# Reordering of the layer-1 layer-norm steps among the Gram-Schmidt steps in the VectorE window loop

A Trainium2 kernel in raw Bass, reviewed for correctness before it was run.

## The reference

~~~python
import numpy as np
import jax
import jax.numpy as jnp
def _softmax(x, axis=-1):
    return jax.nn.softmax(x, axis=axis)
def _gelu(x):
    return jax.nn.gelu(x, approximate=True)
def _silu(x):
    return jax.nn.silu(x)
def _sigmoid(x):
    return jax.nn.sigmoid(x)
def _layernorm(x, axis=-1, eps=1e-05):
    m = jnp.mean(x, axis=axis, keepdims=True)
    v = jnp.var(x, axis=axis, keepdims=True)
    return (x - m) / jnp.sqrt(v + eps)
def _scatter_add(tgt, idx, src, axis=0):
    return tgt.at[idx].add(src)
def _segment_sum(src, seg, n):
    return jax.ops.segment_sum(src, seg, n)
kernel_name = 'mk_cond_seq_d4_seqx_r8_a7887d'
def setup_inputs(seed: int=0):
    np.random.seed(seed)
    _w = jnp.asarray
    def _rec_inputs():
        import jax
        import jax.numpy as jnp
        _rk = jax.random.key(seed)
        x = -7.109e-05 + 0.9999 * jax.random.normal(jax.random.fold_in(_rk, 1), (128, 32, 128), jnp.float32)
        _lenS = 32 - jax.random.randint(jax.random.fold_in(_rk, 7), (128,), 0, max(1, 32 // 4) + 1, jnp.int32)
        _lenS2 = 32 - jax.random.randint(jax.random.fold_in(_rk, 8), (128,), 0, max(1, 32 // 4) + 1, jnp.int32)
        condB_theta = jax.random.uniform(jax.random.fold_in(_rk, 11), (128,), jnp.float32, 0.0, 0.983423)
        condB_phi = jax.random.uniform(jax.random.fold_in(_rk, 12), (128,), jnp.float32, 0.0, 0.961312)
        itok_B_0_7 = jax.random.randint(jax.random.fold_in(_rk, 13), (128,), 0, 8, jnp.int32)
        itok_B_0_15 = jax.random.randint(jax.random.fold_in(_rk, 14), (128,), 0, 16, jnp.int32)
        condB_safetyscore = -0.927215 + 0.920279 * jax.random.normal(jax.random.fold_in(_rk, 15), (128,), jnp.float32)
        return (x, condB_theta, condB_phi, itok_B_0_7, itok_B_0_15, condB_safetyscore)
    x, condB_theta, condB_phi, itok_B_0_7, itok_B_0_15, condB_safetyscore = _rec_inputs()
    def _L0_cond_setup():
        import jax, jax.numpy as jnp
        import numpy as np
        key = jax.random.key(seed)
        k1, k2, k3 = jax.random.split(key, 3)
        B, N, D = (16, 512, 128)
        embeddings = jax.random.normal(k1, (B, N, D), dtype=jnp.float32)
        theta = jax.random.uniform(k2, (B,), dtype=jnp.float32)
        phi = jax.random.uniform(k3, (B,), dtype=jnp.float32)
        return {'embeddings': embeddings, 'theta': theta, 'phi': phi}
    _L0_cond_all = _L0_cond_setup()
    _L0_cond_in = {k: v for k, v in _L0_cond_all.items() if k in ()}
    del _L0_cond_all
    def _L1_cond_setup():
        import jax, jax.numpy as jnp
        import numpy as np
        E, H, I = (8, 128, 512)
        B, S = (4, 128)
        LN_EPS = 1e-12
        key = jax.random.key(seed)
        ks = jax.random.split(key, 8)
        x = jax.random.normal(ks[0], (B, S, H), dtype=jnp.float32)
        expert_idx = jax.random.randint(ks[1], (B,), 0, E, dtype=jnp.int64)
        Wi = jax.random.normal(ks[2], (E, H, I), dtype=jnp.float32) * 0.02
        bi = jnp.zeros((E, I), dtype=jnp.float32)
        Wo = jax.random.normal(ks[3], (E, I, H), dtype=jnp.float32) * 0.02
        bo = jnp.zeros((E, H), dtype=jnp.float32)
        gamma = jnp.ones((E, H), dtype=jnp.float32)
        beta = jnp.zeros((E, H), dtype=jnp.float32)
        return {'input_tensor': x, 'expert_idx': expert_idx, 'Wi': Wi, 'bi': bi, 'Wo': Wo, 'bo': bo, 'gamma': gamma, 'beta': beta}
    _L1_cond_all = _L1_cond_setup()
    _L1_cond_in = {k: v for k, v in _L1_cond_all.items() if k in ('Wi', 'bi', 'Wo', 'bo', 'gamma', 'beta')}
    del _L1_cond_all
    def _L2_cond_setup():
        import jax, jax.numpy as jnp
        import numpy as np
        B, S, D = (32, 128, 128)
        A = 32
        E = 16
        LN_EPS = 1e-05
        key = jax.random.key(seed)
        ks = jax.random.split(key, 10)
        s = lambda fan_in: 1.0 / np.sqrt(fan_in)
        return {'hidden_states': jax.random.normal(ks[0], (B, S, D), dtype=jnp.float32), 'domain_id': jax.random.randint(ks[1], (B,), 0, E, dtype=jnp.int64), 'down_W': jax.random.uniform(ks[2], (A, D), jnp.float32, -s(D), s(D)), 'down_b': jax.random.uniform(ks[3], (A,), jnp.float32, -s(D), s(D)), 'up_W': jax.random.uniform(ks[4], (D, A), jnp.float32, -s(A), s(A)), 'up_b': jax.random.uniform(ks[5], (D,), jnp.float32, -s(A), s(A)), 'expert_W': jax.random.uniform(ks[6], (E, A, A), jnp.float32, -s(A), s(A)), 'expert_b': jax.random.uniform(ks[7], (E, A), jnp.float32, -s(A), s(A)), 'domain_emb': jax.random.normal(ks[8], (E, A), dtype=jnp.float32), 'ln_gamma': jnp.ones((D,), jnp.float32), 'ln_beta': jnp.zeros((D,), jnp.float32)}
    _L2_cond_all = _L2_cond_setup()
    _L2_cond_in = {k: v for k, v in _L2_cond_all.items() if k in ('down_W', 'down_b', 'up_W', 'up_b', 'expert_W', 'expert_b', 'domain_emb', 'ln_gamma', 'ln_beta')}
    del _L2_cond_all
    def _L3_cond_setup():
        import jax, jax.numpy as jnp
        import numpy as np
        TEMPERATURE = 1.0
        ACT_THRESHOLD = 0.1
        MAX_ACT = 1.0
        SAFETY_KNOB = 1.0
        EPS = 1e-08
        def gram_schmidt(X):
            r = X.shape[1]
            Q = X
            for i in range(r):
                q = Q[:, i]
                q = q / (jnp.linalg.norm(q) + EPS)
                Q = Q.at[:, i].set(q)
                coeffs = q @ Q[:, i + 1:]
                Q = Q.at[:, i + 1:].add(-jnp.outer(q, coeffs))
            return Q
        key = jax.random.key(seed)
        ks = jax.random.split(key, 8)
        B, S, D, R = (8, 512, 128, 32)
        init_std = 0.02
        return {'hidden_states': jax.random.normal(ks[0], (B, S, D), jnp.float32), 'safety_score': jax.random.normal(ks[1], (B,), jnp.float32), 'U': jax.random.normal(ks[2], (D, R), jnp.float32) * init_std, 'V': jax.random.normal(ks[3], (D, R), jnp.float32) * init_std, 'safety_bias': jnp.zeros((D,), jnp.float32), 'gate_w1': jax.random.normal(ks[4], (D // 4, D), jnp.float32) * (1.0 / np.sqrt(D)), 'gate_b1': jnp.zeros((D // 4,), jnp.float32), 'gate_w2': jax.random.normal(ks[5], (1, D // 4), jnp.float32) * (1.0 / np.sqrt(D // 4)), 'gate_b2': jnp.zeros((1,), jnp.float32), 'resp_w': jax.random.normal(ks[6], (D, R), jnp.float32) * (1.0 / np.sqrt(R)), 'resp_b': jnp.zeros((D,), jnp.float32)}
    _L3_cond_all = _L3_cond_setup()
    _L3_cond_in = {k: v for k, v in _L3_cond_all.items() if k in ('U', 'V', 'safety_bias', 'gate_w1', 'gate_b1', 'gate_w2', 'gate_b2', 'resp_w', 'resp_b')}
    del _L3_cond_all
    return {'x': x, 'condB_theta': condB_theta, 'condB_phi': condB_phi, 'itok_B_0_7': itok_B_0_7, 'itok_B_0_15': itok_B_0_15, 'condB_safetyscore': condB_safetyscore, 'L1_cond_Wi': _L1_cond_in['Wi'], 'L1_cond_bi': _L1_cond_in['bi'], 'L1_cond_Wo': _L1_cond_in['Wo'], 'L1_cond_bo': _L1_cond_in['bo'], 'L1_cond_gamma': _L1_cond_in['gamma'], 'L1_cond_beta': _L1_cond_in['beta'], 'L2_cond_down_W': _L2_cond_in['down_W'], 'L2_cond_down_b': _L2_cond_in['down_b'], 'L2_cond_up_W': _L2_cond_in['up_W'], 'L2_cond_up_b': _L2_cond_in['up_b'], 'L2_cond_expert_W': _L2_cond_in['expert_W'], 'L2_cond_expert_b': _L2_cond_in['expert_b'], 'L2_cond_domain_emb': _L2_cond_in['domain_emb'], 'L2_cond_ln_gamma': _L2_cond_in['ln_gamma'], 'L2_cond_ln_beta': _L2_cond_in['ln_beta'], 'L3_cond_U': _L3_cond_in['U'], 'L3_cond_V': _L3_cond_in['V'], 'L3_cond_safety_bias': _L3_cond_in['safety_bias'], 'L3_cond_gate_w1': _L3_cond_in['gate_w1'], 'L3_cond_gate_b1': _L3_cond_in['gate_b1'], 'L3_cond_gate_w2': _L3_cond_in['gate_w2'], 'L3_cond_gate_b2': _L3_cond_in['gate_b2'], 'L3_cond_resp_w': _L3_cond_in['resp_w'], 'L3_cond_resp_b': _L3_cond_in['resp_b']}
def reference(x, condB_theta, condB_phi, itok_B_0_7, itok_B_0_15, condB_safetyscore, L1_cond_Wi, L1_cond_bi, L1_cond_Wo, L1_cond_bo, L1_cond_gamma, L1_cond_beta, L2_cond_down_W, L2_cond_down_b, L2_cond_up_W, L2_cond_up_b, L2_cond_expert_W, L2_cond_expert_b, L2_cond_domain_emb, L2_cond_ln_gamma, L2_cond_ln_beta, L3_cond_U, L3_cond_V, L3_cond_safety_bias, L3_cond_gate_w1, L3_cond_gate_b1, L3_cond_gate_w2, L3_cond_gate_b2, L3_cond_resp_w, L3_cond_resp_b):
    import jax
    import jax.numpy as jnp
    def _L0_cond_ref(embeddings, theta, phi):
        import jax, jax.numpy as jnp
        import numpy as np
        B, N, D = embeddings.shape
        e = embeddings.reshape(B, N, D // 4, 4)
        ct = jnp.cos(theta)[:, None, None]
        st = jnp.sin(theta)[:, None, None]
        cp = jnp.cos(phi)[:, None, None]
        sp = jnp.sin(phi)[:, None, None]
        x0, x1, x2, x3 = (e[..., 0], e[..., 1], e[..., 2], e[..., 3])
        out = jnp.stack([x0 * ct + x1 * st, -x0 * st + x1 * ct, x2 * cp + x3 * sp, -x2 * sp + x3 * cp], axis=-1)
        return out.reshape(B, N, D)
    def _L1_cond_ref(input_tensor, expert_idx, Wi, bi, Wo, bo, gamma, beta):
        import jax, jax.numpy as jnp
        import numpy as np
        E, H, I = (8, 128, 512)
        B, S = (4, 128)
        LN_EPS = 1e-12
        Wi_b = Wi[expert_idx]
        bi_b = bi[expert_idx]
        Wo_b = Wo[expert_idx]
        bo_b = bo[expert_idx]
        g_b = gamma[expert_idx]
        be_b = beta[expert_idx]
        h = jax.nn.gelu(jnp.einsum('bsh,bhi->bsi', input_tensor, Wi_b) + bi_b[:, None, :], approximate=False)
        o = jnp.einsum('bsi,bih->bsh', h, Wo_b) + bo_b[:, None, :]
        r = o + input_tensor
        mu = jnp.mean(r, axis=-1, keepdims=True)
        var = jnp.mean(jnp.square(r - mu), axis=-1, keepdims=True)
        y = (r - mu) * jax.lax.rsqrt(var + LN_EPS)
        return y * g_b[:, None, :] + be_b[:, None, :]
    def _L2_cond_ref(hidden_states, domain_id, down_W, down_b, up_W, up_b, expert_W, expert_b, domain_emb, ln_gamma, ln_beta):
        import jax, jax.numpy as jnp
        import numpy as np
        B, S, D = (32, 128, 128)
        A = 32
        E = 16
        LN_EPS = 1e-05
        residual = hidden_states
        hidden = jnp.einsum('bsd,ad->bsa', hidden_states, down_W) + down_b
        hidden = jax.nn.gelu(hidden, approximate=False)
        valid = (domain_id >= 0) & (domain_id < E)
        idx = jnp.clip(domain_id, 0, E - 1)
        Wsel = expert_W[idx]
        bsel = expert_b[idx]
        expert_out = jnp.einsum('bsa,boa->bso', hidden, Wsel) + bsel[:, None, :]
        domain_output = jnp.where(valid[:, None, None], expert_out, hidden)
        hidden = domain_output + domain_emb[idx][:, None, :]
        hidden = jnp.einsum('bsa,da->bsd', hidden, up_W) + up_b
        x = hidden + residual
        mu = jnp.mean(x, axis=-1, keepdims=True)
        var = jnp.mean(jnp.square(x - mu), axis=-1, keepdims=True)
        return (x - mu) * jax.lax.rsqrt(var + LN_EPS) * ln_gamma + ln_beta
    def _L3_cond_ref(hidden_states, safety_score, U, V, safety_bias, gate_w1, gate_b1, gate_w2, gate_b2, resp_w, resp_b):
        import jax, jax.numpy as jnp
        import numpy as np
        TEMPERATURE = 1.0
        ACT_THRESHOLD = 0.1
        MAX_ACT = 1.0
        SAFETY_KNOB = 1.0
        EPS = 1e-08
        def gram_schmidt(X):
            r = X.shape[1]
            Q = X
            for i in range(r):
                q = Q[:, i]
                q = q / (jnp.linalg.norm(q) + EPS)
                Q = Q.at[:, i].set(q)
                coeffs = q @ Q[:, i + 1:]
                Q = Q.at[:, i + 1:].add(-jnp.outer(q, coeffs))
            return Q
        R = resp_w.shape[1]
        U_o = gram_schmidt(U)
        V_o = gram_schmidt(V)
        basis = U_o @ V_o.T
        pooled = hidden_states.mean(axis=1)
        h1 = jax.nn.relu(pooled @ gate_w1.T + gate_b1)
        base_act = jax.nn.sigmoid(h1 @ gate_w2.T + gate_b2)
        mod = jax.nn.sigmoid(safety_score[:, None] / TEMPERATURE)
        knob = jnp.clip(jnp.asarray(SAFETY_KNOB, hidden_states.dtype), ACT_THRESHOLD, MAX_ACT)
        strength = (base_act * mod * knob)[:, None, :]
        proj = hidden_states @ basis
        feats = proj @ basis.T[:, :R]
        response = feats @ resp_w.T + resp_b + safety_bias
        return hidden_states + strength * response
    x = _L0_cond_ref(x, condB_theta, condB_phi)
    x = _L1_cond_ref(x, itok_B_0_7, L1_cond_Wi, L1_cond_bi, L1_cond_Wo, L1_cond_bo, L1_cond_gamma, L1_cond_beta)
    x = _L2_cond_ref(x, itok_B_0_15, L2_cond_down_W, L2_cond_down_b, L2_cond_up_W, L2_cond_up_b, L2_cond_expert_W, L2_cond_expert_b, L2_cond_domain_emb, L2_cond_ln_gamma, L2_cond_ln_beta)
    x = _L3_cond_ref(x, condB_safetyscore, L3_cond_U, L3_cond_V, L3_cond_safety_bias, L3_cond_gate_w1, L3_cond_gate_b1, L3_cond_gate_w2, L3_cond_gate_b2, L3_cond_resp_w, L3_cond_resp_b)
    return x
_drawn_inputs = setup_inputs
def setup_inputs(seed=0):
    import zlib
    import numpy as np
    out = dict(_drawn_inputs(seed))
    spreads = {'L1_cond_bi': (0.0, 0.377),
     'L1_cond_bo': (0.0, 0.1),
     'L1_cond_gamma': (1.0, 0.2),
     'L1_cond_beta': (0.0, 0.1),
     'L2_cond_ln_gamma': (1.0, 0.2),
     'L2_cond_ln_beta': (0.0, 0.1),
     'L3_cond_safety_bias': (0.0, 0.426),
     'L3_cond_gate_b1': (0.0, 0.8),
     'L3_cond_resp_b': (0.0, 0.472)}
    factors = {'L2_cond_down_b': 6.085,
     'L3_cond_V': 8.0,
     'L3_cond_gate_w1': 4.847,
     'L3_cond_gate_w2': 3.833}
    for name, (base, spread) in spreads.items():
        noise = np.random.default_rng([zlib.crc32(name.encode()), seed]).standard_normal(out[name].shape)
        drawn = base * np.exp(spread * noise) if base else spread * noise
        out[name] = jnp.asarray(drawn.astype(out[name].dtype))
    for name, factor in factors.items():
        out[name] = (out[name] * factor).astype(out[name].dtype)
    return out
~~~

## The kernel before

This version passed the check below.

Parts that the change does not touch are left out, as marked.

~~~python
import concourse.bass as bass
from concourse import mybir
from contextlib import ExitStack
def cond_seq_program(nc, x, expert1_col, expert1_row, expert2_col, expert2_row, angles, l1_w, l1_vec,
                     dom_w, rows, ln_rows, const_f, tokmask, params, param_at, out):
    f32, bf16, i32 = mybir.dt.float32, mybir.dt.bfloat16, mybir.dt.int32
    ALU, ACT, AX = mybir.AluOpType, mybir.ActivationFunctionType, mybir.AxisListType
    B, S, D = x.shape
    E1 = l1_w.shape[2]
    E3 = 3 * E1
    IC = l1_w.shape[3] // D
    A = param_at["down_wt"][2]
    E2 = dom_w.shape[0]
    R = param_at["gate_w1t"][2]
    Q = 4
    W = (B + E1 * (Q - 1)) // Q
    NSLOT = W * Q
    WP = -(-W // 4) * 4
    NP = 128
    SC = 8
    NX = S // SC
    PS = 3
    NPERM = (S + PS - 1) // PS
    NK = 4
    NY = 4
    GPQ = 4
    NQ = B * S // (NP * GPQ)
    TQ = NP * GPQ
    TWO_PI_HI, TWO_PI_LO = 6.28125, 0.0019353071795864769
    MAGIC = float(3 * 2 ** 22)
    EPS1, EPS2, EPS3 = 1e-12, 1e-5, 1e-8
    KNOB = min(max(1.0, 0.1), 1.0)
    c_at, c_n = {}, 0
# ... lines 34 to 38 left out
    with ctx:
        def sb(name, shape, dt=f32):
            return ctx.enter_context(nc.sbuf_tensor(name, shape, dt))
        def sem(name):
            return ctx.enter_context(nc.semaphore(name))
# ... lines 44 to 84 left out
        hT = sb("hT", [D, 2, IC * NP])
        bst, mv = sb("bst", [NP, 6]), sb("mv", [NP, 2, 2])
        ve, rstd = sb("ve", [NP, 2]), sb("rstd", [NP, 2])
        yg = sb("yg", [NP, D])
        y1 = sb("y1", [NP, NY, D])
        mhalf = sb("mhalf", [NP, GPQ])
        phalf = sb("phalf", [NP, 1])
        Z, Zp, Zs = sb("Z", [2 * A, 2 * A]), sb("Zp", [2 * A, 2 * A]), sb("Zs", [2 * A, 2 * A])
        gsv = sb("gsv", [2 * A, 8])
        dG = sb("dG", [B, A * A])
        dW = sb("dW", [NP, B // Q, Q, A])
# ... lines 96 to 110 left out
        M = sb("M", [D, D])
# ... lines 112 to 123 left out
        bk = [ctx.enter_context(nc.psum_tensor(f"bank{i}", [128, 512], f32)) for i in range(8)]
        names = """ld_const ld_ids ld_ang ld_mask ld_prm ld_wi ld_wo ld_vec ld_rows ld_ids2 ids_f oh1_done oh1r_done oh2r_done
            cnt_done wcount_a wcount_done start_mm start_done end_done ohw_a ohw_done rank_mm rank_done
            base_mm base_done place_done placed_done pl_mm pl_done ew_mm ew_done row_mm row_done bi_mm bi_done
            ang_a ang_b ang_c ang_d ang_e trig_done nst_done rot_a rot_done perm_mm perm_act perm_dve
            wi_staged mm1_done gelu_done mm2_done oh16_done bo24_done bst_done mv_done ve_done rstd_done yg_done y1_done
            half_done junk_done gram_mm z_done piv_done zs_done gpow_done t0_done gadd_done grec_done t_done
            diag_done dpow_done dadd_done drec_done ts_done post_pe post_cp e2f_a e2f_done e2g_done
            dG_done dwd_done dW_zero dW_done bias_mm bias_done eobd_zero zeros_done xp_done x1T_done down_done hid_done
# ... lines 133 to 143 left out
        x1_dram = nc.dram_tensor("layer1_out", ((B + NSLOT) * S, D), f32, kind="Internal").ap()
        dw_dram = nc.dram_tensor("dw_by_batch", (B, A * A), f32, kind="Internal").ap()
        block = ctx.enter_context(nc.Block())
        H = [[bk[0], bk[1]], [bk[2], bk[3]]]
        OT = [bk[4], bk[5], bk[6]]
# ... lines 149 to 157 left out
        SLOTS = W + 4
        POST = A + 1
# ... lines 160 to 166 left out
        def _(sp):
# ... lines 168 to 173 left out
            ld(sp, bank[:, 1, :, :], l1_w[:, 1], "ld_wo")
            ld(sp, vec[:, :, :, :], l1_vec.partition_broadcast(NP), "ld_vec")
            ld(sp, e2c_i[:, :], expert2_col, "ld_ids2")
            ld(sp, e2r_i[:, :], expert2_row.partition_broadcast(E2), "ld_ids2")
# ... lines 178 to 196 left out
        def _(pool):
# ... lines 198 to 205 left out
            for w in range(SLOTS):
                if w < A:
                    pool.wait_ge(s["piv_done"], w + 1)
                    pool.tensor_tensor(gsv[:, 0:1], Zp[:, w:w + 1], phalf[0:2 * A, :], ALU.pow)\
                        .then_inc(s["gpow_done"], 1)
                v = w - 3
                if 0 <= v < W:
                    pool.wait_ge(s["y1_done"], v + 1)
                    pool.indirect_dma_start(x1_dram, bass.IndirectOffsetOnAxis(row_i[:, v:v + 1], 0),
                                            y1[:, v % NY, :], None).then_inc(s[f"y1_stored_{v % NY}"], 16)
                v = w - 2
                if 0 <= v < W:
# ... lines 218 to 223 left out
                if w == 2:
                    pool.wait_ge(s["e2g_done"], 1)
                    pool.indirect_dma_start(dG[:, :], None, dom_w,
                                            bass.IndirectOffsetOnAxis(e2g_i[:, 0:1], 0)).then_inc(s["dG_done"], 16)
                if w == POST - 1:
                    pool.wait_ge(s["diag_done"], 1)
                    pool.tensor_tensor(gsv[:, 6:7], gsv[:, 5:6], phalf[0:2 * A, :], ALU.pow).then_inc(s["dpow_done"], 1)
            g2 = lnr[:, 0, :].rearrange("p (o d) -> p o d", o=1).broadcast_to([NP, GPQ, D])
            b2 = lnr[:, 1, :].rearrange("p (o d) -> p o d", o=1).broadcast_to([NP, GPQ, D])
            pool.wait_ge(s["ld_rows"], 16 * 2)
            for i in range(NQ + 1):
                if i < NQ:
                    p = i % 2
                    pool.wait_ge(s["mv2_done"], i + 1)
                    after(pool, "y2_done", i - 1)
                    pool.tensor_scalar(ln2s[:, p, 0, :], mv2[:, p, :, 1], EPS2, None, ALU.add).then_inc(s["ve2_done"], 1)
                    pool.tensor_scalar(ln2s[:, p, 2, :], mv2[:, p, :, 0], -1.0, None, ALU.mult).then_inc(s["nmean2_done"], 1)
                    pool.wait_ge(s["ve2_done"], i + 1)
                    pool.tensor_tensor(ln2s[:, p, 1, :], ln2s[:, p, 0, :], mhalf[:, :], ALU.pow).then_inc(s["rstd2_done"], 1)
                    pool.wait_ge(s["nmean2_done"], i + 1)
                    pool.wait_ge(s["rstd2_done"], i + 1)
                    pool.tensor_tensor(ln2s[:, p, 3, :], ln2s[:, p, 2, :], ln2s[:, p, 1, :], ALU.mult).then_inc(s["nmr2_done"], 1)
                if i >= 1:
                    k, p = i - 1, (i - 1) % 2
                    pool.wait_ge(s["y2_done"], k + 1)
                    after(pool, "o_done", k - NK + 1)
                    v = x2k[:, k % NK, :].rearrange("p (g d) -> p g d", g=GPQ)
                    pool.tensor_tensor(v, y2[:, p, :].rearrange("p (g d) -> p g d", g=GPQ), g2, ALU.mult).then_inc(s["x2k_a"], 1)
                    pool.wait_ge(s["x2k_a"], k + 1)
                    pool.tensor_tensor(v, v, b2, ALU.add).then_inc(s["x2k_done"], 1)
        quad = xr[:, :, :].rearrange("b s (k r) -> b s k r", r=4)
        quad_in = xb[:, :, :].rearrange("b s (k r) -> b s k r", r=4)
        @block.scalar
        def _(act):
# ... lines 258 to 307 left out
            for w in range(SLOTS):
# ... lines 309 to 312 left out
                if w < W:
                    after(act, "mm2_done", w - 1)
                    for c in range(IC):
                        if c % 2 == 0:
# ... lines 317 to 327 left out
                               scale=1.0 / S).then_inc(s["h1_done"], 1)
            def gate_tanh(k):
                act.wait_ge(s["st_mm"], k + 1)
                after(act, "sig_done", k)
                act.activation(stg[:, 0, :], bk[7][:, 64:64 + GPQ], ACT.Tanh, bias=hb2[:, :], scale=0.5)\
                   .then_inc(s["tanh_done"], 1)
            def x1_T(i):
                act.wait_ge(s["xp_done"], i + 1)
                after(act, "down_done", i - 1)
                act.activation(x1T[:, i % 2, :], bk[6][:, :], ACT.Copy).then_inc(s["x1T_done"], 1)
            def hidden(i):
                act.wait_ge(s["down_done"], i + 1)
                after(act, "eo_mm", i - 1)
                act.activation(hid[:, i % 2, :], bk[0][:, 0:GPQ * S], ACT.Gelu, bias=db4[:, :]).then_inc(s["hid_done"], 1)
            x1_T(0)
            hidden(0)
            x1_T(1)
            for i in range(NQ + 4):
                if 0 <= i - 4:
                    gate_tanh(i - 4)
                if i + 1 < NQ:
                    hidden(i + 1)
                if i + 2 < NQ:
                    x1_T(i + 2)
                if 1 <= i <= NQ:
                    k, p = i - 1, (i - 1) % 2
                    act.wait_ge(s["nmr2_done"], k + 1)
                    act.wait_ge(s["r2_done"], k + 1)
                    after(act, "y2T_done", k - 1)
                    after(act, "x2k_a", k - 1)
                    for g in range(GPQ):
                        last = act.activation(y2[:, p, g * D:(g + 1) * D], r2[:, p, g * D:(g + 1) * D], ACT.Identity,
                                              scale=ln2s[:, p, 1, g:g + 1], bias=ln2s[:, p, 3, g:g + 1])
                    last.then_inc(s["y2_done"], 1)
                if 0 <= i - 2 < NQ:
                    k, p = i - 2, i % 2
                    act.wait_ge(s["y2T_done"], k + 1)
                    after(act, "z_done3", k - 1)
                    after(act, "pool_done", k - 1)
                    act.activation(x2T[:, p, :], bk[4][:, :], ACT.Identity, scale=lnc[:, 0:1], bias=lnc[:, 1:2])\
                       .then_inc(s["x2T_done"], 1)
                if 0 <= i - 3 < NQ:
                    gate_h1(i - 3)
        @block.vector
        def _(dve):
            def split3(k, full, rest, parts):
                dve.tensor_copy(parts[:, 0, :], full).then_inc(s["rsp_a"], 1)
                dve.wait_ge(s["rsp_a"], k + 1)
                dve.tensor_tensor(rest[:, 0, :], full, parts[:, 0, :], ALU.subtract).then_inc(s["rsp_b"], 1)
                dve.wait_ge(s["rsp_b"], k + 1)
                dve.tensor_copy(parts[:, 1, :], rest[:, 0, :]).then_inc(s["rsp_c"], 1)
                dve.wait_ge(s["rsp_c"], k + 1)
                dve.tensor_tensor(rest[:, 1, :], rest[:, 0, :], parts[:, 1, :], ALU.subtract).then_inc(s["rsp_d"], 1)
                dve.wait_ge(s["rsp_d"], k + 1)
                dve.tensor_copy(parts[:, 2, :], rest[:, 1, :]).then_inc(s["rsp_done"], 1)
            dve.wait_ge(s["ld_ang"], 16)
            dve.tensor_scalar(ang[:, 2:4], ang[:, 0:2], 1.0 / (TWO_PI_HI + TWO_PI_LO), MAGIC, ALU.mult, ALU.add)\
               .then_inc(s["ang_a"], 1)
            dve.wait_ge(s["ang_a"], 1)
            dve.tensor_scalar(ang[:, 8:10], ang[:, 2:4], -MAGIC, None, ALU.add).then_inc(s["ang_b"], 1)
            dve.wait_ge(s["ang_b"], 1)
            dve.scalar_tensor_tensor(ang[:, 2:4], ang[:, 8:10], -TWO_PI_HI, ang[:, 0:2], ALU.mult, ALU.add)\
               .then_inc(s["ang_c"], 1)
            dve.wait_ge(s["ang_c"], 1)
            dve.scalar_tensor_tensor(ang[:, 4:6], ang[:, 8:10], -TWO_PI_LO, ang[:, 2:4], ALU.mult, ALU.add)\
               .then_inc(s["ang_d"], 1)
            dve.wait_ge(s["ang_d"], 1)
            dve.scalar_tensor_tensor(ang[:, 2:4], ang[:, 4:6], -1.0, ang[:, 4:6], ALU.mult, ALU.min).then_inc(s["ang_d"], 1)
            dve.wait_ge(s["ang_d"], 2)
            dve.tensor_scalar(ang[:, 6:8], ang[:, 2:4], float(3.14159265358979 / 2), None, ALU.add).then_inc(s["ang_e"], 1)
            dve.wait_ge(s["ld_ids"], 32)
            dve.tensor_copy(e1c[:, :], e1c_i[:, :])
            dve.tensor_copy(e1r[:, :], e1r_i[:, :]).then_inc(s["ids_f"], 1)
            dve.wait_ge(s["ld_const"], 16)
            dve.wait_ge(s["ids_f"], 1)
            dve.tensor_scalar(oh1r[:, :], e1r[:, :], const("part3", E3), None, ALU.is_equal).then_inc(s["oh1r_done"], 1)
            dve.tensor_scalar(oh1[:, :], const("expert"), e1c[:, :], None, ALU.is_equal).then_inc(s["oh1_done"], 1)
            dve.wait_ge(s["oh1r_done"], 1)
            dve.reduce_sum(cnt[:, 0:1], oh1r[:, :], axis=AX.X).then_inc(s["cnt_done"], 1)
            dve.wait_ge(s["cnt_done"], 1)
            dve.tensor_scalar(cnt[:, 3:4], cnt[:, 0:1], 1.0 / Q, (Q - 1) / Q - (Q - 1) / (2 * Q), ALU.mult, ALU.add)\
               .then_inc(s["wcount_a"], 1)
            dve.wait_ge(s["wcount_a"], 1)
            dve.tensor_scalar(cnt[:, 1:2], cnt[:, 3:4], MAGIC, -MAGIC, ALU.add, ALU.add).then_inc(s["wcount_done"], 1)
            dve.wait_ge(s["rank_mm"], 1)
            dve.tensor_tensor_reduce(out=rank[:, 0:E1], in0=bk[5][:, 0:E1], in1=oh1[:, :], scale=1.0, scalar=0.0,
                                     op0=ALU.mult, op1=ALU.add, accum_out=ang[:, 0:1]).then_inc(s["rank_done"], 1)
            dve.wait_ge(s["start_mm"], 1)
            dve.tensor_copy(cnt[:, 2:3], bk[4][0:E3, 500:501])
            dve.tensor_scalar(start4[:, :], bk[4][0:E3, 500:501], float(Q), None, ALU.mult).then_inc(s["start_done"], 1)
            dve.wait_ge(s["start_done"], 1)
            dve.tensor_tensor(cnt[:, 3:4], cnt[:, 2:3], cnt[:, 1:2], ALU.add).then_inc(s["end_done"], 1)
            dve.wait_ge(s["base_mm"], 1)
            dve.wait_ge(s["rank_done"], 1)
            dve.tensor_copy(ang[:, 1:2], bk[6][:, 0:1]).then_inc(s["base_done"], 1)
            dve.wait_ge(s["base_done"], 1)
            dve.tensor_scalar(place[:, :], const("slots"), ang[:, 0:1], ang[:, 1:2], ALU.subtract, ALU.is_equal)\
               .then_inc(s["place_done"], 1)
            dve.wait_ge(s["place_done"], 1)
            dve.scalar_tensor_tensor(placed[:, :], const("slots"), const("fromend"), place[:, :], ALU.add, ALU.mult)\
               .then_inc(s["placed_done"], 1)
            dve.tensor_scalar(ohw[:, 0, :], const("windows", E3), cnt[:, 2:3], None, ALU.is_ge)
            dve.wait_ge(s["end_done"], 1)
            dve.tensor_scalar(ohw[:, 1, :], const("windows", E3), cnt[:, 3:4], None, ALU.is_lt).then_inc(s["ohw_a"], 1)
            dve.wait_ge(s["ohw_a"], 1)
            dve.tensor_tensor(ohw[:, 0, :], ohw[:, 0, :], ohw[:, 1, :], ALU.mult).then_inc(s["ohw_done"], 1)
            dve.wait_ge(s["trig_done"], 1)
            dve.tensor_scalar(ang[:, 6:8], ang[:, 8:10], -1.0, None, ALU.mult).then_inc(s["nst_done"], 1)
            dve.wait_ge(s["nst_done"], 1)
            def perm_copy(k):
                dve.wait_ge(s["perm_mm"], k + 1)
                m = min(PS, S - k * PS)
                dve.tensor_copy(xT[:, :, k * PS:k * PS + m, :],
                                bk[k % 4][:, 0:m * NSLOT].rearrange("p (s w q) -> p w s q", s=m, q=Q)).then_inc(s["perm_dve"], 1)
            for k in range(NX):
                dve.wait_ge(s["rot_a"], k + 1)
                r = slice(k * SC, (k + 1) * SC)
                for o, i_, c in ((0, 1, 8), (1, 0, 6), (2, 3, 9), (3, 2, 7)):
                    last = dve.scalar_tensor_tensor(quad[:, r, :, o], quad_in[:, r, :, i_], ang[:, c:c + 1],
                                                    quad[:, r, :, o], ALU.mult, ALU.add)
                last.then_inc(s["rot_done"], 1)
                if k == 1:
                    dve.wait_ge(s["ew_mm"], 1)
                    dve.tensor_copy(ew_i[:, :], bk[5][0:1, 0:WP]).then_inc(s["ew_done"], 1)
                if k == 3:
                    dve.wait_ge(s["pl_mm"], 1)
                    dve.tensor_copy(pl_row[:, :], bk[6][0:1, 256:256 + NSLOT]).then_inc(s["pl_done"], 1)
            for k in range(1, NPERM, 2):
                perm_copy(k)
                if k == 3:
                    dve.wait_ge(s["gram_mm"], 1)
                    dve.tensor_copy(Z[:, 0:A], bk[7][0:2 * A, 0:A])
                    dve.tensor_copy(Z[:, A:2 * A], const("eye32", 2 * A)).then_inc(s["z_done"], 1)
                if k == 5:
                    dve.tensor_copy(oh16[:, :], ohw[:, 0, :]).then_inc(s["oh16_done"], 1)
                    split3(0, param("l1_bo"), bo_rest, bo3)
                    dve.wait_ge(s["rsp_done"], 1)
                    dve.tensor_scalar(bo24[:, 0, :], bo3[:, 0, :], const("third", E3)[:, 0:1], None, ALU.mult)\
                       .then_inc(s["bo24_done"], 1)
                    for k in (1, 2):
                        dve.wait_ge(s["bo24_done"], k)
                        dve.scalar_tensor_tensor(bo24[:, k, :], bo3[:, k, :], const("third", E3)[:, k:k + 1],
                                                 bo24[:, k - 1, :], ALU.mult, ALU.add).then_inc(s["bo24_done"], 1)
                if k == 9:
                    dve.wait_ge(s["row_mm"], 1)
                    dve.tensor_tensor(row_i[:, :], bk[6][:, 0:W], const("rowbase"), ALU.add)\
                       .then_inc(s["row_done"], 1)
            dve.wait_ge(s["ew_done"], 1)
            dve_load, dve_expert = expert_regs(dve, "dve")
            keep, rot = [0] * A, [(k + 1) % A for k in range(A)]
            def of_expert(w, k):
                return vec[:, bass.ds(dve_expert(w), 1), k, :].rearrange("p o d -> p (o d)")
            for w in range(SLOTS):
                j, v, u = w, w - 2, w - 3
                gs = j < A
                if gs:
                    dve.wait_ge(s["z_done"], j + 1)
                    dve.stream_shuffle(Zp[:, :], Z[:, :], keep).then_inc(s["piv_done"], 1)
                if gs:
                    dve.stream_shuffle(Zs[:, :], Z[:, :], rot).then_inc(s["zs_done"], 1)
                if 0 <= u < W:
                    dve.wait_ge(s["rstd_done"], u + 1)
                    dve.scalar_tensor_tensor(y1[:, u % NY, :], yg[:, :], rstd[:, u % 2:u % 2 + 1], of_expert(u, 1),
                                             ALU.mult, ALU.add).then_inc(s["y1_done"], 1)
                if 0 <= v < W:
                    dve_load(v)
                    dve.wait_ge(s["mm2_done"], v + 1)
                    dve.bn_stats(bst[:, :], OT[v % 3][:, 0:NP]).then_inc(s["bst_done"], 1)
                if gs:
                    dve.wait_ge(s["zs_done"], j + 1)
                    a0 = c_at["lastrow"][0]
                    dve.tensor_tensor(gsv[:, 1:2], Zs[:, j:j + 1], cst[0:2 * A, a0 + j:a0 + j + 1], ALU.mult)\
                       .then_inc(s["t0_done"], 1)
                if 0 <= v < W:
                    dve.wait_ge(s["bst_done"], v + 1)
                    dve.bn_aggr(mv[:, v % 2, :], bst[:, :]).then_inc(s["mv_done"], 1)
                if gs:
                    dve.wait_ge(s["gpow_done"], j + 1)
                    dve.tensor_scalar(gsv[:, 2:3], gsv[:, 0:1], EPS3, None, ALU.add).then_inc(s["gadd_done"], 1)
                if v == 0:
                    dve.wait_ge(s["ld_vec"], 16)
                if 0 <= v < W:
                    dve.wait_ge(s["mv_done"], v + 1)
                    dve.scalar_tensor_tensor(yg[:, :], OT[v % 3][:, 0:NP], mv[:, v % 2, 0:1], of_expert(v, 0),
                                             ALU.subtract, ALU.mult).then_inc(s["yg_done"], 1)
                if gs:
                    dve.wait_ge(s["gadd_done"], j + 1)
                    dve.reciprocal(gsv[:, 3:4], gsv[:, 2:3]).then_inc(s["grec_done"], 1)
                if 0 <= v < W:
                    dve.tensor_scalar(ve[:, v % 2:v % 2 + 1], mv[:, v % 2, 1:2], EPS1, None, ALU.add)\
                       .then_inc(s["ve_done"], 1)
                if gs:
                    dve.wait_ge(s["grec_done"], j + 1)
                    dve.tensor_scalar(gsv[:, 4:5], gsv[:, 1:2], gsv[:, 3:4], gsv[:, 3:4], ALU.mult, ALU.mult)\
                       .then_inc(s["t_done"], 1)
                if gs:
                    dve.wait_ge(s["t_done"], j + 1)
                    dve.scalar_tensor_tensor(Z[:, :], Zp[:, :], gsv[:, 4:5], Zs[:, :], ALU.mult, ALU.add)\
                       .then_inc(s["z_done"], 1)
                if w == 1:
                    dve.wait_ge(s["ld_ids2"], 32)
                    dve.tensor_copy(e2f[:, :], e2c_i[:, :])
                    dve.tensor_copy(e2r[:, :], e2r_i[:, :]).then_inc(s["e2f_a"], 1)
                    dve.wait_ge(s["e2f_a"], 1)
                    dve.tensor_scalar(e2f[:, :], e2f[:, :], 1.0, 0.0, ALU.add, ALU.max)
                    dve.tensor_scalar(e2r[:, :], e2r[:, :], 1.0, 0.0, ALU.add, ALU.max).then_inc(s["e2f_done"], 1)
                    dve.wait_ge(s["e2f_done"], 1)
                    dve.tensor_scalar(e2g_i[:, :], e2f[:, :], float(E2 - 1), None, ALU.min).then_inc(s["e2g_done"], 1)
                    dve.tensor_scalar(oh2r[:, :], e2r[:, :], float(E2 - 1), const("part", E2), ALU.min, ALU.is_equal)\
                       .then_inc(s["oh2r_done"], 1)
                if w == 3:
                    dve.wait_ge(s["bias_mm"], 1)
                    dve.tensor_copy(biasT[:, :], bk[7][:, 64:64 + B // Q]).then_inc(s["bias_done"], 1)
                if w == POST - 1:
                    dve.wait_ge(s["z_done"], A + 1)
                    dve.tensor_tensor_reduce(out=Zp[:, 0:A], in0=Z[:, 0:A], in1=const("eye32", 2 * A), scale=1.0,
                                             scalar=0.0, op0=ALU.mult, op1=ALU.add, accum_out=gsv[:, 5:6])\
                       .then_inc(s["diag_done"], 1)
                if w == POST:
                    dve.wait_ge(s["dpow_done"], 1)
                    dve.tensor_scalar(gsv[:, 7:8], gsv[:, 6:7], EPS3, None, ALU.add).then_inc(s["dadd_done"], 1)
                    dve.wait_ge(s["dadd_done"], 1)
                    dve.reciprocal(gsv[:, 6:7], gsv[:, 7:8]).then_inc(s["drec_done"], 1)
                    dve.wait_ge(s["drec_done"], 1)
                    dve.tensor_scalar(Zs[:, 0:A], Z[:, A:2 * A], gsv[:, 6:7], None, ALU.mult).then_inc(s["ts_done"], 1)
                if w == POST + 1:
                    dve.wait_ge(s["ld_rows"], 16 * 2)
                    split3(1, rrow[:, 2, :], rrow[:, 3:5, :], rsp[:, 0, :, :])
                if w == POST + 2:
                    dve.tensor_tensor(rrow[:, 5, :], rrow[:, 0, :], rrow[:, 1, :], ALU.add).then_inc(s["rrow_a"], 1)
                    dve.wait_ge(s["rrow_a"], 1)
                    split3(2, rrow[:, 5, :], rrow[:, 6:8, :], rsp[:, 1, :, :])
            dve.tensor_scalar(hb2[:, :], gb2[:, :], 0.5, None, ALU.mult).then_inc(s["hb2_done"], 1)
            dve.wait_ge(s["saf_a"], 1)
            dve.tensor_scalar(saf[:, 0, :], saf[:, 1, :], 0.5 * KNOB, 0.5 * KNOB, ALU.mult, ALU.add).then_inc(s["saf_done"], 1)
            dve.wait_ge(s["saf_done"], 1)
            def pool_sum(k):
                p = k % 2
                dve.wait_ge(s["x2T_done"], k + 1)
                after(dve, "h1_mm", k - 1)
                dve.reduce_sum(pooled[:, p, :], x2T[:, p, :].rearrange("p (b s) -> p b s", s=S), axis=AX.X)\
                   .then_inc(s["pool_done"], 1)
            def finish(k):
                p = k % 2
                dve.wait_ge(s["tanh_done"], k + 1)
                dve.tensor_scalar(stg[:, 1, :], stg[:, 0, :], 0.5, 0.5, ALU.mult, ALU.add).then_inc(s["sig_done"], 1)
                dve.wait_ge(s["sig_done"], k + 1)
                dve.tensor_tensor(stt_[:, p, :], stg[:, 1, :], saf[:, 0, GPQ * k:GPQ * (k + 1)], ALU.mult)\
                   .then_inc(s["st_done"], 1)
                dve.wait_ge(s["st_done"], k + 1)
                dve.wait_ge(s["z_done3"], k + 1)
                dve.wait_ge(s["x2k_done"], k + 1)
                after(dve, "out_done", 16 * (k - 1))
                for g in range(GPQ):
                    last = dve.scalar_tensor_tensor(oS[:, p, g, :], Z3[k % 2][:, g * D:(g + 1) * D], stt_[:, p, g:g + 1],
                                                    x2k[:, k % NK, g * D:(g + 1) * D], ALU.mult, ALU.add)
                last.then_inc(s["o_done"], 1)
            dve.wait_ge(s["eobd_zero"], 1)
            for i in range(NQ + 4):
                if i < NQ:
                    dve.wait_ge(s["eo_mm"], i + 1)
                    after(dve, "up_done", i)
                    for q in range(Q):
                        bb = biasT[A * q:A * q + A, GPQ * i:GPQ * (i + 1)].rearrange("p (g o) -> p g o", o=1)\
                            .broadcast_to([A, GPQ, S])
                        last = dve.tensor_tensor(eobd[A * q:A * q + A, :, q, :],
                                                 bk[1][A * q:A * q + A, 0:GPQ * S].rearrange("p (g s) -> p g s", g=GPQ),
                                                 bb, ALU.add)
                    last.then_inc(s["eobd_done"], 1)
                if 0 <= i - 3 < NQ:
                    pool_sum(i - 3)
                if i >= 4:
                    finish(i - 4)
                if i < NQ:
                    p = i % 2
                    dve.wait_ge(s["up_done"], i + 1)
                    dve.wait_ge(s[f"ld_x1_{i}"], 16)
                    after(dve, "y2_done", i - 1)
                    after(dve, "mv2_done", i)
                    dve.tensor_tensor(r2[:, p, :], bk[2][:, :], x1k[:, i, :], ALU.add).then_inc(s["r2_done"], 1)
                    dve.wait_ge(s["r2_done"], i + 1)
                    for g in range(GPQ):
                        dve.bn_stats(bst2[:, g, :], r2[:, p, g * D:(g + 1) * D]).then_inc(s["bst2_done"], 1)
                    after(dve, "nmean2_done", i - 1)
                    for g in range(GPQ):
                        dve.wait_ge(s["bst2_done"], GPQ * i + g + 1)
                        last = dve.bn_aggr(mv2[:, p, g, :], bst2[:, g, :])
                    last.then_inc(s["mv2_done"], 1)
        @block.tensor
        def _(pe):
            mm = pe.matmul
            def keep_warm(n):
                for _ in range(n):
                    mm(bk[2][:, :], zeros[:, 0:NP], zeros[:, :], start=True, stop=True)
            pe.wait_ge(s["zeros_done"], 1)
            keep_warm(3)
            pe.wait_ge(s["oh1_done"], 1)
            mm(bk[5][:, 0:E1], const("before"), oh1[:, :], start=True, stop=True).then_inc(s["rank_mm"], 1)
            pe.wait_ge(s["wcount_done"], 1)
            mm(bk[4][0:E3, 500:501], const("before8", E1), cnt[0:E1, 1:2], start=True, stop=True).then_inc(s["start_mm"], 1)
            pe.wait_ge(s["start_done"], 1)
            mm(bk[6][:, 0:1], oh1r[0:E1, :], start4[0:E1, :], start=True, stop=True).then_inc(s["base_mm"], 1)
            keep_warm(1)
            pe.wait_ge(s["ohw_done"], 1)
            pe.wait_ge(s["rank_done"], 1)
            mm(bk[5][0:1, 0:WP], const("part", E1), ohw[0:E1, 0, :], start=True, stop=True).then_inc(s["ew_mm"], 1)
            keep_warm(1)
            pe.wait_ge(s["place_done"], 1)
            for k in range(NPERM):
                for t in range(k * PS, min(S, (k + 1) * PS)):
                    if t % SC == 0:
                        pe.wait_ge(s["rot_done"], t // SC + 1)
                    if t == k * PS and k >= 4:
                        pe.wait_ge(s["perm_act" if k % 2 == 0 else "perm_dve"], k // 2 - 1)
                    last = mm(bk[k % 4][:, (t - k * PS) * NSLOT:(t - k * PS + 1) * NSLOT], xr[:, t, :], place[:, :],
                              start=True, stop=True)
                last.then_inc(s["perm_mm"], 1)
                if k == 1:
                    pe.wait_ge(s["placed_done"], 1)
                    mm(bk[6][0:1, 256:256 + NSLOT], const("ones"), placed[:, :], start=True, stop=True)\
                        .then_inc(s["pl_mm"], 1)
                if k == 3:
                    pe.wait_ge(s["ld_prm"], 16)
                    for m in range(2):
                        last = mm(bk[7][A * m:A * m + A, 0:A], uv_s[:, m * A:(m + 1) * A], uv_s[:, m * A:(m + 1) * A], start=True, stop=True)
                    last.then_inc(s["gram_mm"], 1)
                    for c in range(IC):
                        last = mm(bk[4][:, c * W:(c + 1) * W], bi_s[:, c * D:(c + 1) * D], ohw[0:E1, 0, 0:W], start=True, stop=True)
                    last.then_inc(s["bi_mm"], 1)
                if k == 7:
                    pe.wait_ge(s["pl_done"], 1)
                    pe.wait_ge(s["ld_mask"], 16)
                    for q in range(Q):
                        last = mm(bk[6][:, 0:W], mask[:, q * NP:(q + 1) * NP],
                                  pl_row[:, :].rearrange("o (w q) -> o w q", q=Q)[:, :, q], start=(q == 0),
                                  stop=(q == Q - 1))
                    last.then_inc(s["row_mm"], 1)
            pe.wait_ge(s["perm_act"], (NPERM + 1) // 2)
            pe.wait_ge(s["perm_dve"], NPERM // 2)
            pe.wait_ge(s["bi_done"], 1)
            pe.wait_ge(s["ew_done"], 1)
            pe.wait_ge(s["oh16_done"], 1)
            pe.wait_ge(s["bo24_done"], 3)
            pe_load, pe_expert = expert_regs(pe, "pe")
            def up_to_tokens(w):
                pe_load(w)
                e = pe_expert(w)
                after(pe, "yg_done", w - 2)
                mm(OT[w % 3][:, 0:NP], oh16[:, w:w + 1].broadcast_to([E3, NP]), bo24[:, 2, :], start=True, stop=False)
                mm(OT[w % 3][:, 0:NP], xT[:, w, :, :].rearrange("p s q -> p (s q)"), ident, start=False, stop=False)
                for c in range(IC):
                    pe.wait_ge(s["gelu_done"], w * IC + c + 1)
                    last = mm(OT[w % 3][:, 0:NP], hT[:, w % 2, c * NP:(c + 1) * NP],
                              bank[:, 1, bass.ds(e, 1), c * D:(c + 1) * D].rearrange("p o d -> p (o d)"),
                              start=False, stop=(c == IC - 1))
                last.then_inc(s["mm2_done"], 1)
            def post(n):
                t7 = bk[7]
# ... lines 686 to 804 left out
def kernel(**inputs):
# ... lines 806 to 811 left out
    B, S, D = a["x"].shape
    E1, E2 = a["L1_cond_Wi"].shape[0], a["L2_cond_expert_W"].shape[0]
    A = a["L2_cond_down_W"].shape[0]
    Q = 4
    W = (B + E1 * (Q - 1)) // Q
    NSLOT = W * Q
    p = np.arange(128)
    lastrow = np.where((p[:, None] % A) <= A - 2 - np.arange(A)[None], -1.0, 0.0)
    WP = -(-W // 4) * 4
    tokmask = np.concatenate([-S * (p[None] % Q == q) for q in range(Q)], axis=1).astype(f)
    rowbase = S * (B + Q * np.arange(W)[None] + p[:, None] % Q) + p[:, None] // Q
    const = np.concatenate([
        np.eye(128), (p[:, None] < p[None, :]), np.tile(np.arange(NSLOT), (128, 1)), np.tile(np.arange(E1), (128, 1)),
        p[:, None], lastrow, np.eye(A)[p % A], (p[:, None] < np.arange(3 * E1)[None] % E1),
        p[:, None] % E1, p[:, None] // E1 == np.arange(3)[None],
        np.tile(np.arange(WP), (128, 1)), B - p[:, None], rowbase, np.ones((128, 1))],
        axis=1).astype(f)
# ... lines 829 to 835 left out
    parts = {
        "uv": np.concatenate([a["L3_cond_U"], a["L3_cond_V"]], axis=1),
        "uv_t": np.concatenate([a["L3_cond_U"].T, a["L3_cond_V"].T], axis=1),
        "l1_bi": a["L1_cond_bi"], "l1_bo": np.tile(a["L1_cond_bo"], (3, 1)),
        "down_wt": a["L2_cond_down_W"].T, "down_b4": np.tile(a["L2_cond_down_b"], Q).reshape(Q * A, 1),
        "up_t4": np.tile(a["L2_cond_up_W"].T, (Q, 1)),
# ... lines 842 to 845 left out
        "gate_w2": a["L3_cond_gate_w2"].reshape(-1, 1), "gate_b2": np.tile(a["L3_cond_gate_b2"].reshape(1, 1), (128, 1)),
# ... lines 847 to 867 left out
    for name, v in ins.items():
        v = np.ascontiguousarray(v)
        arrays[f"in_{name}"] = v
        args[name] = nc.dram_tensor(f"in_{name}", v.shape, mybir.dt.from_np(v.dtype), kind="ExternalInput").ap()
    out = nc.dram_tensor("out_0", (B, S, D), mybir.dt.float32, kind="ExternalOutput").ap()
# ... lines 873 to 876 left out
~~~

## The change

In each trip of the window loop, VectorE runs one Gram-Schmidt step over `Z` and the layer norm of one expert window, two dependent chains of short instructions. The edit interleaves them more evenly. `bn_stats` now starts before the previous window's `y1`, `gadd` moves ahead of `bn_aggr`, and the centring into `yg` moves behind the pivot scale. GpSimd thus gets the variance (`ve`) sooner, and more of the waits on a VectorE result have other work in front of them.

~~~diff
--- before.py
+++ after.py
@@ -484,33 +484,27 @@
                     dve.wait_ge(s["z_done"], j + 1)
                     dve.stream_shuffle(Zp[:, :], Z[:, :], keep).then_inc(s["piv_done"], 1)
                 if gs:
                     dve.stream_shuffle(Zs[:, :], Z[:, :], rot).then_inc(s["zs_done"], 1)
+                if 0 <= v < W:
+                    dve_load(v)
+                    dve.wait_ge(s["mm2_done"], v + 1)
+                    dve.bn_stats(bst[:, :], OT[v % 3][:, 0:NP]).then_inc(s["bst_done"], 1)
                 if 0 <= u < W:
                     dve.wait_ge(s["rstd_done"], u + 1)
                     dve.scalar_tensor_tensor(y1[:, u % NY, :], yg[:, :], rstd[:, u % 2:u % 2 + 1], of_expert(u, 1),
                                              ALU.mult, ALU.add).then_inc(s["y1_done"], 1)
-                if 0 <= v < W:
-                    dve_load(v)
-                    dve.wait_ge(s["mm2_done"], v + 1)
-                    dve.bn_stats(bst[:, :], OT[v % 3][:, 0:NP]).then_inc(s["bst_done"], 1)
                 if gs:
                     dve.wait_ge(s["zs_done"], j + 1)
                     a0 = c_at["lastrow"][0]
                     dve.tensor_tensor(gsv[:, 1:2], Zs[:, j:j + 1], cst[0:2 * A, a0 + j:a0 + j + 1], ALU.mult)\
                        .then_inc(s["t0_done"], 1)
+                if gs:
+                    dve.wait_ge(s["gpow_done"], j + 1)
+                    dve.tensor_scalar(gsv[:, 2:3], gsv[:, 0:1], EPS3, None, ALU.add).then_inc(s["gadd_done"], 1)
                 if 0 <= v < W:
                     dve.wait_ge(s["bst_done"], v + 1)
                     dve.bn_aggr(mv[:, v % 2, :], bst[:, :]).then_inc(s["mv_done"], 1)
-                if gs:
-                    dve.wait_ge(s["gpow_done"], j + 1)
-                    dve.tensor_scalar(gsv[:, 2:3], gsv[:, 0:1], EPS3, None, ALU.add).then_inc(s["gadd_done"], 1)
-                if v == 0:
-                    dve.wait_ge(s["ld_vec"], 16)
-                if 0 <= v < W:
-                    dve.wait_ge(s["mv_done"], v + 1)
-                    dve.scalar_tensor_tensor(yg[:, :], OT[v % 3][:, 0:NP], mv[:, v % 2, 0:1], of_expert(v, 0),
-                                             ALU.subtract, ALU.mult).then_inc(s["yg_done"], 1)
                 if gs:
                     dve.wait_ge(s["gadd_done"], j + 1)
                     dve.reciprocal(gsv[:, 3:4], gsv[:, 2:3]).then_inc(s["grec_done"], 1)
                 if 0 <= v < W:
@@ -519,8 +513,14 @@
                 if gs:
                     dve.wait_ge(s["grec_done"], j + 1)
                     dve.tensor_scalar(gsv[:, 4:5], gsv[:, 1:2], gsv[:, 3:4], gsv[:, 3:4], ALU.mult, ALU.mult)\
                        .then_inc(s["t_done"], 1)
+                if v == 0:
+                    dve.wait_ge(s["ld_vec"], 16)
+                if 0 <= v < W:
+                    dve.wait_ge(s["mv_done"], v + 1)
+                    dve.scalar_tensor_tensor(yg[:, :], OT[v % 3][:, 0:NP], mv[:, v % 2, 0:1], of_expert(v, 0),
+                                             ALU.subtract, ALU.mult).then_inc(s["yg_done"], 1)
                 if gs:
                     dve.wait_ge(s["t_done"], j + 1)
                     dve.scalar_tensor_tensor(Z[:, :], Zp[:, :], gsv[:, 4:5], Zs[:, :], ALU.mult, ALU.add)\
                        .then_inc(s["z_done"], 1)
~~~

## The check

The check is the build for the chip, then a run in the instruction-level simulator with its race detector on. The run must end, and the outputs must be finite and agree with the reference within bounds. The ways it can end:

A. it passes
B. a data race: two accesses to the same memory (SBUF, PSUM or DRAM) that nothing orders, a PSUM bank conflict among them
C. a semaphore race: a wait that different increments can meet, or an increment or clear that is not ordered with a wait and can change what the wait sees
D. deadlock or hang: instructions wait on each other for ever, whether the build finds the cycle, the simulator stops, or the run times out
E. NaN or inf turns up in an output or on the way
F. wrong values: finite, but they differ from the reference by more than the check allows
G. a read of memory that was never written or still holds another tile's data, or an access out of bounds
H. the build refuses the kernel: no space, an operand or instruction that the hardware rules do not allow, or a check of the builder such as low-precision accumulation
I. the chip stops the program with an error

## The review, before the run

Sizes: B=128, E1=8, Q=4, so W=38. A=32, SLOTS=42 and POST=33. The window steps use v=w-2 and u=w-3; the Gram-Schmidt steps run for w<32.

**`mv`: bn_aggr to ve (least trust).** `dve.bn_aggr(mv[:, v % 2, :], bst[:, :])` raises `mv_done`. The old order then ran `dve.wait_ge(s["mv_done"], v + 1)`, `yg`, and `ve`, so that one wait covered both readers of `mv`. The edit moves the wait together with `yg` to behind the `t_done` step. `dve.tensor_scalar(ve[...], mv[:, v % 2, 1:2], EPS1, ...)` stays where it was and now runs before the wait.

At w=2 (v=0) the new order is gadd, bn_aggr, wait `gadd_done`, reciprocal, ve. `gadd_done` is raised by an instruction issued before bn_aggr, so it proves nothing about bn_aggr. The reciprocal's own semaphore is awaited only after ve. For w≥32 there is not even a reciprocal, and ve directly follows bn_aggr.

The Trainium skill's VectorE page says that program order does not make a same-engine read-after-write safe. A small statistic read as the next operand comes back stale. The rest of this kernel follows that rule: `rsp_a` to `rsp_d`, `bst2_done` per group and `ve2_done` on GpSimd are all waits of an engine on itself. A race detector that needed those waits should report this pair.

**`yg`: yg to y1.** y1 waits only for `rstd_done` u+1, which follows from `ve_done` u+1. In the old order ve came after yg, so `ve_done` also proved that yg had finished. Now ve precedes yg and that proof is gone.
- For w<32, the wait on `z_done` j+1 covers it, because the previous trip's Z update is issued after yg.
- At w=32 (u=29) no such wait remains. `mm2_done` 31 gives only `yg_done` ≥ 28 through `after(pe, "yg_done", w - 2)`, while 30 is needed.
- The tail waits at w=33, 34 and 35 cover u=31, 32 and 33. The pairs u=29, 30 and 34 to 37 remain open.

**Expert register.** `dve_load(v)` now precedes `of_expert(u, 1)` with u=v-1. `expert_regs` is not shown. If its registers hold one window, or a group of four without a spare group (`WP` is rounded up to 4), y1 takes another expert's beta at some windows. That would give wrong values, but a race report would come first.

**Checked and found safe.**
- `bst`: bn_stats(v) overwrites what bn_aggr(v-1) read, and the `mv_done` wait before yg(v-1) orders this. bn_aggr(v) waits for `bst_done`.
- `yg` overwrite: y1(u) is issued before bn_aggr(v), and yg(v) waits for `mv_done`.
- `ve` and `rstd` slots: y1(u) has waited for `rstd_done` v before ve(v) is written, and `ve_done` follows y1(u).
- `gsv`: t0, gadd, reciprocal and scale still sit behind `zs_done`, `gpow_done`, `gadd_done` and `grec_done`. `t0` completes before the reciprocal on the same engine.
- OT banks: yg(v) is the last reader and still raises `yg_done`. PE waits for w-2 before it rewrites the same bank three windows later.
- `ld_vec`: its wait still precedes the first use of `vec`, in yg(0).
- Counts: each semaphore is raised as often as before.
- Deadlock: bn_stats needs `mm2_done` v+1, and PE for that window needs `yg_done` v-2 from earlier trips. GpSimd needs `ve_done` and `y1_done`, which no longer wait behind anything new that depends on GpSimd's later slots.
- Shapes, dtypes and operands are unchanged, so a build refusal is unlikely.

Chances: A 6%, B 84%, C 1%, D 1%, E 1%, F 4%, G 2%, H 0.5%, I 0.5%.

Forecast: B.

## The result

The version failed with a data race.

~~~text
RaceCondition: Single-core race (core 0)
READ(mv) without proper synchronization with prior op WRITE(mv) which is DVE instruction #86, but this READ is only synchronized with DVE instructions through #85.
Prior Instruction I-1607 : DVE BNStatsAggregate wait:S[bst_done]>=1 out=[dt.float32@mv_set:[[4, 128], [1, 2]]] in=[dt.float32@bst_set:[[6, 128], [1, 6]]]  update:S[mv_done]++1
Current Instruction I-1610 : DVE TensorScalarPtr out=[dt.float32@ve_set:[[2, 128], [1, 1]]] in=[dt.float32@mv_set+1:[[4, 128], [1, 1]], 0.000000000001] op0=AluOpType.add reverse0=False op1=AluOpType.bypass reverse1=False apply_transpose=False is_tensor_scalar_addr=False is_scalar_tensor_tensor=False is_tensor_tensor_scan=False negate_second_output=False  update:S[ve_done]++1
~~~

## The repair

A later version passed the same check. Against the failing version:

~~~diff
--- before.py
+++ after.py
@@ -479,53 +479,53 @@
                 return vec[:, bass.ds(dve_expert(w), 1), k, :].rearrange("p o d -> p (o d)")
             for w in range(SLOTS):
                 j, v, u = w, w - 2, w - 3
                 gs = j < A
                 if gs:
                     dve.wait_ge(s["z_done"], j + 1)
                     dve.stream_shuffle(Zp[:, :], Z[:, :], keep).then_inc(s["piv_done"], 1)
                 if gs:
                     dve.stream_shuffle(Zs[:, :], Z[:, :], rot).then_inc(s["zs_done"], 1)
+                if gs:
+                    dve.wait_ge(s["zs_done"], j + 1)
+                    a0 = c_at["lastrow"][0]
+                    dve.tensor_tensor(gsv[:, 1:2], Zs[:, j:j + 1], cst[0:2 * A, a0 + j:a0 + j + 1], ALU.mult)\
+                       .then_inc(s["t0_done"], 1)
                 if 0 <= v < W:
                     dve_load(v)
                     dve.wait_ge(s["mm2_done"], v + 1)
                     dve.bn_stats(bst[:, :], OT[v % 3][:, 0:NP]).then_inc(s["bst_done"], 1)
                 if 0 <= u < W:
                     dve.wait_ge(s["rstd_done"], u + 1)
                     dve.scalar_tensor_tensor(y1[:, u % NY, :], yg[:, :], rstd[:, u % 2:u % 2 + 1], of_expert(u, 1),
                                              ALU.mult, ALU.add).then_inc(s["y1_done"], 1)
-                if gs:
-                    dve.wait_ge(s["zs_done"], j + 1)
-                    a0 = c_at["lastrow"][0]
-                    dve.tensor_tensor(gsv[:, 1:2], Zs[:, j:j + 1], cst[0:2 * A, a0 + j:a0 + j + 1], ALU.mult)\
-                       .then_inc(s["t0_done"], 1)
+                if 0 <= v < W:
+                    dve.wait_ge(s["bst_done"], v + 1)
+                    dve.bn_aggr(mv[:, v % 2, :], bst[:, :]).then_inc(s["mv_done"], 1)
                 if gs:
                     dve.wait_ge(s["gpow_done"], j + 1)
                     dve.tensor_scalar(gsv[:, 2:3], gsv[:, 0:1], EPS3, None, ALU.add).then_inc(s["gadd_done"], 1)
+                if v == 0:
+                    dve.wait_ge(s["ld_vec"], 16)
                 if 0 <= v < W:
-                    dve.wait_ge(s["bst_done"], v + 1)
-                    dve.bn_aggr(mv[:, v % 2, :], bst[:, :]).then_inc(s["mv_done"], 1)
+                    dve.wait_ge(s["mv_done"], v + 1)
+                    dve.scalar_tensor_tensor(yg[:, :], OT[v % 3][:, 0:NP], mv[:, v % 2, 0:1], of_expert(v, 0),
+                                             ALU.subtract, ALU.mult).then_inc(s["yg_done"], 1)
                 if gs:
                     dve.wait_ge(s["gadd_done"], j + 1)
                     dve.reciprocal(gsv[:, 3:4], gsv[:, 2:3]).then_inc(s["grec_done"], 1)
                 if 0 <= v < W:
                     dve.tensor_scalar(ve[:, v % 2:v % 2 + 1], mv[:, v % 2, 1:2], EPS1, None, ALU.add)\
                        .then_inc(s["ve_done"], 1)
                 if gs:
                     dve.wait_ge(s["grec_done"], j + 1)
                     dve.tensor_scalar(gsv[:, 4:5], gsv[:, 1:2], gsv[:, 3:4], gsv[:, 3:4], ALU.mult, ALU.mult)\
                        .then_inc(s["t_done"], 1)
-                if v == 0:
-                    dve.wait_ge(s["ld_vec"], 16)
-                if 0 <= v < W:
-                    dve.wait_ge(s["mv_done"], v + 1)
-                    dve.scalar_tensor_tensor(yg[:, :], OT[v % 3][:, 0:NP], mv[:, v % 2, 0:1], of_expert(v, 0),
-                                             ALU.subtract, ALU.mult).then_inc(s["yg_done"], 1)
                 if gs:
                     dve.wait_ge(s["t_done"], j + 1)
                     dve.scalar_tensor_tensor(Z[:, :], Zp[:, :], gsv[:, 4:5], Zs[:, :], ALU.mult, ALU.add)\
                        .then_inc(s["z_done"], 1)
                 if w == 1:
                     dve.wait_ge(s["ld_ids2"], 32)
                     dve.tensor_copy(e2f[:, :], e2c_i[:, :])
                     dve.tensor_copy(e2r[:, :], e2r_i[:, :]).then_inc(s["e2f_a"], 1)
                     dve.wait_ge(s["e2f_a"], 1)
~~~

## Which parts matter

Each of these was run through the same check:

- only the part of the repair at lines 488 to 488 (from `if 0 <= v < W:`) of the failing version: failed with a data race ("RaceCondition: Single-core race (core 0) / WRITE(gsv) without proper synchronization with prior op WRITE(gsv) which is DVE instruction #63, but this WRITE is only synchronized with DVE instructions through #62. / Prior Instruction I-1565 : DVE TensorTensor wait:S[zs_done]>=1 out=[dt.float32@gsv_set+1:[[8, 64], [1, 1]]] in=[dt.float32@Zs_set:[[64, 64], [1, 1]], dt.float32@cst_set+417:[[589, 64], [1, 1]]] op=AluOpType.mult  update:S[t0_done]++1")
- only the part of the repair at lines 496 to 500 (from `if gs:`) of the failing version: read memory that it had not written, or went out of bounds ("RuntimeError: Attempt to read data for sbuf tensor gsv (id: 54) accessed memory that's uninitialized")
- only the part of the repair at lines 504 to 506 (from `if 0 <= v < W:`) of the failing version: deadlocked ("DeadlockException: Deadlock detected! / simulate(): machine quiescent with 12 timeline(s) still parked — deadlock: /   core 0 I-128: parked on SemWait { wait: SyncWait { sync_type: semaphore, id: 156, ant_name: Some("ve_done"), wait_mode: sem_ge_imm, wait_value: Some(1), wait_reg: None }, receive_overhead_ns: 35 }")
- the repair without its part at lines 488 to 488 (from `if 0 <= v < W:`) of the failing version: read memory that it had not written, or went out of bounds ("RuntimeError: Attempt to read data for sbuf tensor gsv (id: 54) accessed memory that's uninitialized")
- the repair without its part at lines 496 to 500 (from `if gs:`) of the failing version: failed with a data race ("RaceCondition: Single-core race (core 0) / WRITE(gsv) without proper synchronization with prior op WRITE(gsv) which is DVE instruction #63, but this WRITE is only synchronized with DVE instructions through #62. / Prior Instruction I-1565 : DVE TensorTensor wait:S[zs_done]>=1 out=[dt.float32@gsv_set+1:[[8, 64], [1, 1]]] in=[dt.float32@Zs_set:[[64, 64], [1, 1]], dt.float32@cst_set+417:[[589, 64], [1, 1]]] op=AluOpType.mult  update:S[t0_done]++1")
- the repair without its part at lines 504 to 506 (from `if 0 <= v < W:`) of the failing version: failed with a data race ("RaceCondition: Single-core race (core 0) / WRITE(mv) without proper synchronization with prior op WRITE(mv) which is DVE instruction #85, but this WRITE is only synchronized with DVE instructions through #84. / Prior Instruction I-1605 : DVE BNStatsAggregate wait:S[bst_done]>=1 out=[dt.float32@mv_set:[[4, 128], [1, 2]]] in=[dt.float32@bst_set:[[6, 128], [1, 6]]]  update:S[mv_done]++1")

## Why

The fault is an engine reading its own result with no wait on that result in between. VectorE writes `mv` with `dve.bn_aggr(mv[:, v % 2, :], bst[:, :]).then_inc(s["mv_done"], 1)` and reads the variance with `dve.tensor_scalar(ve[:, v % 2:v % 2 + 1], mv[:, v % 2, 1:2], EPS1, None, ALU.add)`.

The second line has no wait of its own. Before the change it stood behind `dve.wait_ge(s["mv_done"], v + 1)`, the wait in front of `yg`. The change carried that wait away with `yg`, to a place behind `ve`.

The tool's numbers can be counted out. The variant with a doubled `t0` names the `t0` of w=0 as #63, and the failing version has the same two shuffles in front of it.
- w=0: #61 and #62 shuffles, #63 t0, #64 gadd, #65 reciprocal, #66 scale, #67 Z update.
- w=1: #68 to #74 the same seven, then #75 to #80 the six `e2` instructions.
- w=2 (v=0): #81 and #82 shuffles, #83 bn_stats, #84 t0, #85 gadd, #86 bn_aggr.

The reciprocal then waits for `gadd_done`, which proves VectorE only through #85. `ve` follows and reads what #86 writes. That is the message: prior op #86, "only synchronized with DVE instructions through #85". The printed `ve` instruction carries no wait.

In the repair, lines 504 to 506 bring the `ld_vec` wait, `dve.wait_ge(s["mv_done"], v + 1)` and `yg` in front of the reciprocal and `ve`. Lines 517 to 522, where they stood, are deleted. One real wait again lies between bn_aggr and both readers of `mv`, so this cures the fault and does not merely quiet the check.

It also puts `yg` ahead of `ve` again. By reading, `rstd_done` then again implies that `yg` has finished before `y1` reads it, if `rstd` follows `ve_done` in the GpSimd lines left out. In the failing version that pair looks open at some trips from w=32 on. The run stopped at w=2, so no run shows it.

Moving `t0` ahead of bn_stats, and bn_aggr ahead of gadd, looks like scheduling that this cure does not need. No run separates it, because every part cuts a move in half:
- Line 488 alone, or the repair without 496 to 500, has `t0` twice per trip. The second write of `gsv` races with #63 at w=0, before `mv` is reached.
- Lines 496 to 500 alone, or the repair without line 488, has no `t0`. `gsv[:, 1:2]` is then never written, and the read is uninitialised.
- Lines 504 to 506 alone leave no bn_aggr. In code order VectorE meets the `mv_done` wait first and the `ve` that raises `ve_done` after it. Nothing raises `mv_done`, so VectorE stops there, and the printed waiter stays parked on `ve_done` >= 1.
- The repair without 504 to 506 has bn_aggr twice. At w=2 the order is #83 t0, #84 bn_stats, #85 bn_aggr, #86 gadd, then bn_aggr again, proven only through #84. That matches its message.

A smaller repair follows from this: take the failing version and move only the `ld_vec` wait, the `mv_done` wait and `yg` to just ahead of the reciprocal (not run).

## On a chip

It could do harm: the Trainium skill's VectorE page reports that a same-engine read-after-write with no semaphore can return stale data, and that one intervening DVE instruction removed the effect in its measurements. For w=2 to 31 the reciprocal stands between bn_aggr and `ve`, but for the eight windows v=30 to 37 `ve` directly follows bn_aggr, and a stale read there would take the variance left in that slot two windows earlier, giving finite wrong values. The page did not measure this instruction pair and nothing here was run on a chip.

## The review in hindsight

The review was right in letter, cause and place. The deciding step was to follow the wait and not the arithmetic: it saw that "that one wait covered both readers of `mv`", and that the edit moved the wait with one reader while the other "stays where it was and now runs before the wait".

It then asked what the remaining wait proves: "`gadd_done` is raised by an instruction issued before bn_aggr, so it proves nothing about bn_aggr." The message says exactly this with #85 and #86, at w=2, the trip the review worked out.

Its second finding, `yg` to `y1` at some trips from w=32 on, holds by reading, given that `rstd` follows `ve_done`. The run ended before reaching it, so it is not run.

Its doubt about `dve_load(v)` standing ahead of `of_expert(u, 1)` was rightly left conditional, since `expert_regs` is among the lines left out. The repair keeps that order and passes, so it was not a fault. No real flaw in the review is visible.

## What to carry to other kernels

When a wait moves together with one instruction, list every other reader of the buffer it covers; a later reader without a wait of its own may have been relying on it. On VectorE, program order does not make a read of the previous result safe, so each such pair needs a wait that reaches as far as the producer, or an explicit drain. A wait on an instruction issued earlier than the producer proves nothing about it, and the number in a race message's "only synchronized with DVE instructions through" names how far the proof reaches.
